# A change to a kernel

A Trainium2 kernel in raw Bass. Each change is traced through the code before it is run; then its result is given, and at the end why.

## The inputs

From the reference program:

~~~python
kernel_name = 'mk_adj_preln_d2_adj_r2_6b0c4a'
~~~

The reference program's inputs, by name, type and shape:

~~~text
x: float32 [16, 512, 128]
adj: int32 [16, 512, 512]
L0_gnn_weight: float32 [3, 128, 128]
L0_gnn_w_ih: float32 [384, 128]
L0_gnn_w_hh: float32 [384, 128]
L0_gnn_b_ih: float32 [384]
L0_gnn_b_hh: float32 [384]
L1_gnn_W: float32 [128, 128]
L1_gnn_a: float32 [1, 256]
~~~

## The kernel

This version passes the check below. Parts that the changes do not touch are left out, as marked.

~~~python
from contextlib import ExitStack
import concourse.bass as bass
from concourse import mybir
F32 = mybir.dt.float32
F32R = mybir.dt.float32r
BF16 = mybir.dt.bfloat16
I32 = mybir.dt.int32
ALU = mybir.AluOpType
ACT = mybir.ActivationFunctionType
P = 128
RING = 4
EPS = 1e-5
SLOPE = 0.2
NEG = -2.0 ** 53
def graph_block(nc, x, adj, inner, outer, out):
    B, _, C, D = x.shape
    N = C * P
    LAYERS = 3
    assert D == P and LAYERS == 3 and C == 4
    GA, GB = LAYERS, LAYERS + 1
    ITERATIONS = B + GB
    def on(i, place):
        return not isinstance(i, int) or 0 <= i - place < B
    def through(i, s):
        if isinstance(i, int):
            return sum(on(j, t) for j in range(i + 1) for t in (2, 1, 0) if j < i or t >= s)
        return i * 3 - s
    def before(i, s):
        return through(i, s) - on(i, s) if isinstance(i, int) else i * 3 - s - 1
    def steps_before(i, s):
        return not isinstance(i, int) or before(i, s) > 0
    def gru_done(i):
        return isinstance(i, int) and i == ITERATIONS - 2
    with ExitStack() as ctx:
        def sb(name, shape, dt=F32):
            return ctx.enter_context(nc.sbuf_tensor(name, shape, dt))
        def bank(name):
            return ctx.enter_context(nc.psum_tensor(name, [P, 512], F32))
        def sem(name):
            return ctx.enter_context(nc.semaphore(name))
        ident = sb("ident", [P, P])
        halves = sb("halves", [P, C])
        inner_in = sb("inner_in", [P, (LAYERS + 3) * D])
# ... lines 44 to 55 left out
        A_ring = sb("A_ring", [P, RING, C, N], F32R)
        neg_ring = sb("neg_ring", [P, RING, C, N], BF16)
        st1 = sb("st1", [P, C, 6])
        mv1 = sb("mv1", [P, C, 2])
        ve1 = sb("ve1", [P, C])
        rstd1 = sb("rstd1", [P, C])
        mr1 = sb("mr1", [P, C])
        off1 = sb("off1", [P, C])
        h0 = sb("h0", [P, C, D])
        nat_hi = [sb(f"nat_hi{s}", [P, C, D], F32R) for s in range(LAYERS)]
        nat_lo = [sb(f"nat_lo{s}", [P, C, D], F32R) for s in range(LAYERS)]
        hT = [sb(f"hT{s}", [P, N]) for s in range(LAYERS + 1)]
        hT_hi = [sb(f"hT_hi{s}", [P, N], F32R) for s in range(LAYERS)]
        hT_lo = [sb(f"hT_lo{s}", [P, N], F32R) for s in range(LAYERS)]
        agg_hi = sb("agg_hi", [P, N], F32R)
        agg_lo = sb("agg_lo", [P, N], F32R)
        hnb = sb("hnb", [P, N])
        tr = sb("tr", [P, N])
        tz = sb("tz", [P, N])
        gn = sb("gn", [P, N])
        rv = sb("rv", [P, N])
        npre = sb("npre", [P, N])
        kept = sb("kept", [P, N])
        fresh = sb("fresh", [P, N])
        x2 = sb("x2", [P, 2, C, D])
        st2 = sb("st2", [P, C, 6])
        mv2 = sb("mv2", [P, C, 2])
        ve2 = sb("ve2", [P, C])
        rstd2 = sb("rstd2", [P, C])
        x2c = sb("x2c", [P, C, D])
        h2n = sb("h2n", [P, C, D])
        h2T = sb("h2T", [P, N])
        hp = sb("hp", [P, 2, C, D + 2])
        g = sb("g", [P, 2, C, N])
        gmax = sb("gmax", [P, 2, C])
        top = sb("top", [P, C])
        ltop = sb("ltop", [P, C])
        nb1 = sb("nb1", [P, 2, C])
        nb2 = sb("nb2", [P, 2, C])
        e1 = sb("e1", [P, 2, N])
        e2 = sb("e2", [P, 2, N])
        prob = sb("prob", [P, C, N])
        psums = sb("psums", [P, 2, C])
        rsum = sb("rsum", [P, 2, C])
        probT = sb("probT", [P, 2, C, P])
        out_sb = sb("out_sb", [P, C, D])
        X, R, Z, HN, IN = (bank(n) for n in ("X", "R", "Z", "HN", "IN"))
        G0, G1, G2 = (bank(n) for n in ("G0", "G1", "G2"))
        inner_loaded, outer_loaded, stored = sem("inner_loaded"), sem("outer_loaded"), sem("stored")
        x_loaded = [sem(f"x_loaded{j}") for j in range(2)]
        adj_loaded = [sem(f"adj_loaded{j}") for j in range(2)]
        ident_zero, consts = sem("ident_zero"), sem("consts")
        bsum_done, bias_done = sem("bsum_done"), sem("bias_done")
        whh_hi_done, whh_lo_done = sem("whh_hi_done"), sem("whh_lo_done")
        wi_made = [sem(f"wi_made{l}") for l in range(LAYERS)]
        wi_hi_done = [sem(f"wi_hi_done{l}") for l in range(LAYERS)]
        wi_lo_done = [sem(f"wi_lo_done{l}") for l in range(LAYERS)]
        wa_made, wa_done = sem("wa_made"), sem("wa_done")
        mv1_done, eps1_done, rstd1_done = sem("mv1_done"), sem("eps1_done"), sem("rstd1_done")
        st1_done, mr1_done, off1_done, h0_done = (sem(n) for n in ("st1_done", "mr1_done", "off1_done", "h0_done"))
        A_done, neg_done = sem("A_done"), sem("neg_done")
        agg_mm, hn_mm, r_mm, z_mm, in_mm = (sem(n) for n in ("agg_mm", "hn_mm", "r_mm", "z_mm", "in_mm"))
        agg_hi_done, agg_lo_done = sem("agg_hi_done"), sem("agg_lo_done")
        hnb_done, tr_done, tz_done, gn_done = (sem(n) for n in ("hnb_done", "tr_done", "tz_done", "gn_done"))
        rv_done, npre_done, kept_done = sem("rv_done"), sem("npre_done"), sem("kept_done")
        fresh_done, h_done = sem("fresh_done"), sem("h_done")
        hi_done = [sem(f"hi_done{s}") for s in range(LAYERS)]
        lo_done = [sem(f"lo_done{s}") for s in range(LAYERS)]
        turned = [sem(f"turned{s}") for s in range(LAYERS)]
        nat_hi_done = [sem(f"nat_hi_done{s}") for s in range(LAYERS)]
        nat_lo_done = [sem(f"nat_lo_done{s}") for s in range(LAYERS)]
        hT0_done = sem("hT0_done")
        g_turned, x2_done, st2_done, mv2_done = (sem(n) for n in ("g_turned", "x2_done", "st2_done", "mv2_done"))
        eps2_done, rstd2_done, x2c_done, h2n_done = (sem(n) for n in ("eps2_done", "rstd2_done", "x2c_done", "h2n_done"))
        h2_turned, h2T_done, fj_mm, hp_mm = (sem(n) for n in ("h2_turned", "h2T_done", "fj_mm", "hp_mm"))
        hp_done, g_done, top_done, ltop_done, nb_done = (sem(n) for n in ("hp_done", "g_done", "top_done", "ltop_done", "nb_done"))
        exp_done, prob_done, prob_turned, probT_done = (sem(n) for n in ("exp_done", "prob_done", "prob_turned", "probT_done"))
        att_mm, rsum_done, out_done = sem("att_mm"), sem("rsum_done"), sem("out_done")
        block = ctx.enter_context(nc.Block())
        @block.sync
        def _(sp):
            sp.sem_inc(stored, 16)
            def load_weights():
                sp.dma_start(outer_in[:], outer).then_inc(outer_loaded, 16)
                sp.dma_start(inner_in[:], inner).then_inc(inner_loaded, 16)
            def load_x(i, k):
                if i >= RING:
                    sp.wait_ge(x2_done, i - GA)
                if i >= 2:
                    sp.wait_ge(x_loaded[i % 2], i // 2 * 16)
                sp.dma_start(x_ring[:, k], x[i]).then_inc(x_loaded[i % 2], 16)
            def load_adjacency(i, k):
                if i >= 2:
                    sp.wait_ge(A_done, i - 1)
                    sp.wait_ge(neg_done, i - 1)
                    sp.wait_ge(adj_loaded[i % 2], i // 2 * 16)
                sp.dma_start(adj_raw[:, k % 2], adj[i]).then_inc(adj_loaded[i % 2], 16)
            def store(j):
                sp.wait_ge(out_done, (j + 1) * C)
                sp.dma_start(out[j], out_sb[:]).then_inc(stored, 16)
            load_x(0, 0)
            load_adjacency(0, 0)
            load_weights()
            for i in range(1, ITERATIONS + 1):
                if on(i, 0):
                    load_x(i, i % RING)
                    load_adjacency(i, i % RING)
                if on(i, GB + 1):
                    store(i - (GB + 1))
            sp.wait_ge(stored, 16 * (B + 1))
        @block.gpsimd
        def _(pool):
            pool.memset(ident[:], 0.0).then_inc(ident_zero, 1)
            pool.memset(halves[:], -0.5)
            pool.wait_ge(ident_zero, 1)
            pool.affine_select(out=ident[:], in_=ident[:], compare_op=ALU.not_equal, fill=1.0, base=0,
                               pattern=[[-1, P]], channel_multiplier=1).then_inc(consts, 1)
            def norm_scale(i, k):
                if on(i, 0):
                    pool.wait_ge(mv1_done, (i + 1) * C)
                    if i > 0:
                        pool.wait_ge(h0_done, i * C)
                    pool.tensor_scalar(ve1[:], mv1[:, :, 1], EPS, 0.25, ALU.add, ALU.mult).then_inc(eps1_done, 1)
                    pool.wait_ge(eps1_done, i + 1)
                    pool.tensor_tensor(rstd1[:], ve1[:], halves[:], ALU.pow).then_inc(rstd1_done, 1)
                    pool.wait_ge(rstd1_done, i + 1)
                    pool.tensor_tensor(mr1[:], mv1[:, :, 0], rstd1[:], ALU.mult).then_inc(mr1_done, 1)
                    pool.wait_ge(mr1_done, i + 1)
                    pool.tensor_scalar(off1[:], mr1[:], -1.0, None, ALU.mult).then_inc(off1_done, 1)
            def natural_low0(i, k):
                if on(i, 0):
                    pool.wait_ge(nat_hi_done[0], i + 1)
                    pool.tensor_tensor(nat_lo[0][:], h0[:], nat_hi[0][:].bitcast(F32),
                                       ALU.subtract).then_inc(nat_lo_done[0], 1)
            def state_low(i, k, s):
                if on(i, max(s - 1, 0)):
                    if s == 0:
                        pool.wait_ge(hT0_done, i + 1)
                    pool.wait_ge(hi_done[s], i + 1 - max(s - 1, 0))
                    pool.tensor_tensor(hT_lo[s][:], hT[s][:], hT_hi[s][:].bitcast(F32), ALU.subtract).then_inc(lo_done[s], 1)
            def centre2(i, k):
                if on(i, GA):
                    pool.wait_ge(mv2_done, (i - (GA - 1)) * C)
                    pool.tensor_tensor(x2c[:], x2[:, k % 2], mv2[:, :, 0:1].broadcast_to([P, C, D]),
                                       ALU.subtract).then_inc(x2c_done, 1)
            def scale2(i, k):
                if on(i, GA):
                    pool.wait_ge(mv2_done, (i - (GA - 1)) * C)
                    pool.tensor_scalar(ve2[:], mv2[:, :, 1], EPS, None, ALU.add).then_inc(eps2_done, 1)
                    pool.wait_ge(eps2_done, i - (GA - 1))
                    pool.tensor_tensor(rstd2[:], ve2[:], halves[:], ALU.pow).then_inc(rstd2_done, 1)
            def normed2(i, k):
                if on(i, GA):
                    pool.wait_ge(x2c_done, i - (GA - 1))
                    pool.wait_ge(rstd2_done, i - (GA - 1))
                    pool.tensor_tensor(h2n[:], x2c[:], rstd2[:].rearrange("p (c o) -> p c o", o=1).broadcast_to([P, C, D]),
                                       ALU.mult).then_inc(h2n_done, 1)
            def full(i):
                natural_low0(i, i % RING)
                scale2(i, i % RING)
                centre2(i, i % RING)
                normed2(i, i % RING)
                norm_scale(i + 1, (i + 1) % RING)
                state_low(i, i % RING, 1)
# ... lines 220 to 260 left out
        def _(act):
            def wi_high(l):
                act.wait_ge(wi_made[l], 1)
                act.activation(wi_hi[:, l], (G0, G1, G2)[l][:, 0:3 * D], ACT.Identity, scale=0.5).then_inc(wi_hi_done[l], 1)
            def normed(i, k):
                if on(i, 0):
                    act.wait_ge(off1_done, i + 1)
                    for c in range(C):
                        act.activation(h0[:, c], x_ring[:, k, c], ACT.Relu, bias=off1[:, c:c + 1],
                                       scale=rstd1[:, c:c + 1]).then_inc(h0_done, 1)
            def natural_high0(i, k):
                if on(i, 0):
                    act.wait_ge(h0_done, (i + 1) * C)
                    act.copy(nat_hi[0][:], h0[:]).then_inc(nat_hi_done[0], 1)
            def first_state(i, k):
                if on(i, 0):
                    act.wait_ge(turned[0], i + 1)
                    act.copy(hT[0][:], X[:]).then_inc(hT0_done, 1)
            def first_state_high(i, k):
                if on(i, 0):
                    act.wait_ge(turned[0], i + 1)
                    act.copy(hT_hi[0][:], X[:]).then_inc(hi_done[0], 1)
            def state_high(i, k, s):
                if on(i, s - 1):
                    act.wait_ge(h_done, through(i, s - 1))
                    act.copy(hT_hi[s][:], hT[s][:]).then_inc(hi_done[s], 1)
            def natural_high(i, k, s):
                if on(i, 1):
                    act.wait_ge(turned[s], i)
                    act.copy(nat_hi[s][:], X[:]).then_inc(nat_hi_done[s], 1)
            def neighbours_high(i, k, s):
                if on(i, s):
                    act.wait_ge(agg_mm, through(i, s))
                    act.copy(agg_hi[:], X[:]).then_inc(agg_hi_done, 1)
            def own_candidate(i, k, s):
                if on(i, s):
                    act.wait_ge(hn_mm, through(i, s))
                    if steps_before(i, s):
                        act.wait_ge(rv_done, before(i, s))
                    if not steps_before(i, s):
                        act.wait_ge(bias_done, 1)
                    act.activation(hnb[:], HN[:], ACT.Identity, bias=bias[:, 2:3]).then_inc(hnb_done, 1)
            def reset_gate(i, k, s):
                if on(i, s):
                    act.wait_ge(r_mm, through(i, s))
                    if steps_before(i, s):
                        act.wait_ge(rv_done, before(i, s))
                    if not steps_before(i, s):
                        act.wait_ge(bias_done, 1)
                    act.activation(tr[:], R[:], ACT.Tanh, bias=bias[:, 0:1], scale=0.5).then_inc(tr_done, 1)
            def update_gate(i, k, s):
                if on(i, s):
                    act.wait_ge(z_mm, through(i, s))
                    if steps_before(i, s):
                        act.wait_ge(fresh_done, before(i, s))
                    if not steps_before(i, s):
                        act.wait_ge(bias_done, 1)
                    act.activation(tz[:], Z[:], ACT.Tanh, bias=bias[:, 1:2], scale=0.5).then_inc(tz_done, 1)
            def candidate(i, k, s):
                if on(i, s):
                    act.wait_ge(npre_done, through(i, s))
                    if steps_before(i, s):
                        act.wait_ge(h_done, before(i, s))
                    act.activation(gn[:], npre[:], ACT.Tanh, bias=vecs[:, 2:3]).then_inc(gn_done, 1)
            def attention_input(i, k):
                if on(i, GA):
                    act.wait_ge(h2_turned, i - (GA - 1))
                    act.activation(h2T[:], (Z if gru_done(i) else G0)[:], ACT.Relu).then_inc(h2T_done, 1)
            def values(i, k):
                if on(i, GA):
                    act.wait_ge(hp_mm, i - (GA - 1))
                    three_own, last_own = (X, IN) if gru_done(i) else (G1, G2)
                    act.copy(hp[:, k % 2, 0:C - 1], three_own[:, 0:(C - 1) * (D + 2)])
                    act.copy(hp[:, k % 2, C - 1], last_own[:, 0:D + 2]).then_inc(hp_done, 1)
            def exps(i, k, c):
                if on(i, GB):
                    if c == 0:
                        act.wait_ge(nb_done, (i - (GB - 1)) * 2)
                    if c >= 2:
                        act.wait_ge(prob_done, (i - GB) * C + (c - 1))
                    act.activation(e1[:, c % 2], g[:, k % 2, c], ACT.Exp, bias=nb1[:, k % 2, c:c + 1])
                    act.activation(e2[:, c % 2], g[:, k % 2, c], ACT.Exp, bias=nb2[:, k % 2, c:c + 1], scale=SLOPE).then_inc(exp_done, 1)
            def turned_prob(i, k, c):
                if on(i, GB):
                    act.wait_ge(prob_turned, (i - GB) * C + (c + 1))
                    act.copy(probT[:, c % 2], G1[:]).then_inc(probT_done, 1)
# ... lines 347 to 573 left out
        def _(dve):
            def whh_high():
                dve.wait_ge(outer_loaded, 16)
                dve.tensor_scalar(whh_hi[:, 0:2 * D], whhT[:, 0:2 * D], 0.5, None, ALU.mult)
                dve.tensor_scalar(whh_hi[:, 2 * D:], whhT[:, 2 * D:], 0.25, None, ALU.mult).then_inc(whh_hi_done, 1)
            def whh_low():
                dve.wait_ge(whh_hi_done, 1)
                dve.scalar_tensor_tensor(out=whh_lo[:, 0:2 * D], in0=whhT[:, 0:2 * D], scalar=0.5,
                                         in1=whh_hi[:, 0:2 * D].bitcast(F32), op0=ALU.mult, op1=ALU.subtract)
                dve.scalar_tensor_tensor(out=whh_lo[:, 2 * D:], in0=whhT[:, 2 * D:], scalar=0.25,
                                         in1=whh_hi[:, 2 * D:].bitcast(F32), op0=ALU.mult, op1=ALU.subtract).then_inc(whh_lo_done, 1)
            def biases():
                dve.wait_ge(outer_loaded, 16)
                dve.tensor_tensor(bsum[:], vecs[:, 0:3], vecs[:, 3:6], ALU.add).then_inc(bsum_done, 1)
                dve.tensor_scalar(bias[:, 2:3], vecs[:, 5:6], 0.5, None, ALU.mult)
                dve.wait_ge(bsum_done, 1)
                dve.tensor_scalar(bias[:, 0:2], bsum[:, 0:2], 0.5, None, ALU.mult).then_inc(bias_done, 1)
            def wi_low(l):
                dve.wait_ge(wi_hi_done[l], 1)
                dve.scalar_tensor_tensor(out=wi_lo[:, l], in0=(G0, G1, G2)[l][:, 0:3 * D], scalar=0.5, in1=wi_hi[:, l].bitcast(F32),
                                         op0=ALU.mult, op1=ALU.subtract).then_inc(wi_lo_done[l], 1)
            def attention_vectors():
                dve.wait_ge(wa_made, 1)
                dve.tensor_copy(wT[:, D:D + 2], Z[:, 0:2]).then_inc(wa_done, 1)
            def x_stats(i, k):
                if on(i, 0):
                    dve.wait_ge(x_loaded[i % 2], i // 2 * 16 + 16)
                    if i > 0:
                        dve.wait_ge(mv1_done, i * C)
                    for c in range(C):
                        dve.bn_stats(st1[:, c], x_ring[:, k, c]).then_inc(st1_done, 1)
            def x_mean(i, k):
                if on(i, 0):
                    dve.wait_ge(st1_done, (i + 1) * C)
                    if i > 0:
                        dve.wait_ge(mr1_done, i)
                    for c in range(C):
                        dve.bn_aggr(mv1[:, c], st1[:, c]).then_inc(mv1_done, 1)
            def natural_low0(i, k):
                if on(i, 0):
                    dve.wait_ge(nat_hi_done[0], i + 1)
                    dve.tensor_tensor(nat_lo[0][:], h0[:], nat_hi[0][:].bitcast(F32),
                                      ALU.subtract).then_inc(nat_lo_done[0], 1)
            def adjacency(i, k):
                if on(i, 0):
                    dve.wait_ge(adj_loaded[i % 2], i // 2 * 16 + 16)
                    dve.tensor_scalar(A_ring[:, k], adj_raw[:, k % 2], 0.0, None, ALU.not_equal).then_inc(A_done, 1)
            def mask(i, k):
                if on(i, 0):
                    dve.wait_ge(adj_loaded[i % 2], i // 2 * 16 + 16)
                    dve.tensor_scalar(neg_ring[:, k], adj_raw[:, k % 2], 0.0, NEG, ALU.is_le,
                                      ALU.mult).then_inc(neg_done, 1)
            def natural_high0(i, k):
                if on(i, 0):
                    dve.wait_ge(h0_done, (i + 1) * C)
                    dve.tensor_copy(nat_hi[0][:], h0[:]).then_inc(nat_hi_done[0], 1)
            def state_high(i, k, s):
                if on(i, s - 1):
                    dve.wait_ge(h_done, through(i, s - 1))
                    dve.tensor_copy(hT_hi[s][:], hT[s][:]).then_inc(hi_done[s], 1)
            def state_low(i, k, s):
                if on(i, max(s - 1, 0)):
                    if s == 0:
                        dve.wait_ge(hT0_done, i + 1)
                    dve.wait_ge(hi_done[s], i + 1 - max(s - 1, 0))
                    dve.tensor_tensor(hT_lo[s][:], hT[s][:], hT_hi[s][:].bitcast(F32), ALU.subtract).then_inc(lo_done[s], 1)
            def natural_low(i, k, s):
                if on(i, 1):
                    dve.wait_ge(nat_hi_done[s], i)
                    dve.tensor_tensor(nat_lo[s][:], X[:], nat_hi[s][:].bitcast(F32), ALU.subtract).then_inc(nat_lo_done[s], 1)
            def neighbours_low(i, k, s):
                if on(i, s):
                    dve.wait_ge(agg_hi_done, through(i, s))
                    dve.tensor_tensor(agg_lo[:], X[:], agg_hi[:].bitcast(F32), ALU.subtract).then_inc(agg_lo_done, 1)
            def reset(i, k, s):
                if on(i, s):
                    dve.wait_ge(tr_done, through(i, s))
                    dve.wait_ge(hnb_done, through(i, s))
                    if steps_before(i, s):
                        dve.wait_ge(npre_done, before(i, s))
                    dve.scalar_tensor_tensor(out=rv[:], in0=tr[:], scalar=1.0, in1=hnb[:], op0=ALU.add,
                                             op1=ALU.mult).then_inc(rv_done, 1)
            def before_tanh(i, k, s):
                if on(i, s):
                    dve.wait_ge(rv_done, through(i, s))
                    dve.wait_ge(in_mm, through(i, s))
                    if steps_before(i, s):
                        dve.wait_ge(gn_done, before(i, s))
                    dve.tensor_tensor(npre[:], rv[:], IN[:], ALU.add).then_inc(npre_done, 1)
            def keep(i, k, s):
                if on(i, s):
                    dve.wait_ge(tz_done, through(i, s))
                    if steps_before(i, s):
                        dve.wait_ge(h_done, before(i, s))
                    dve.scalar_tensor_tensor(out=kept[:], in0=tz[:], scalar=1.0, in1=hT[s][:], op0=ALU.add,
                                             op1=ALU.mult).then_inc(kept_done, 1)
            def renew(i, k, s):
                if on(i, s):
                    dve.wait_ge(gn_done, through(i, s))
                    dve.wait_ge(tz_done, through(i, s))
                    dve.scalar_tensor_tensor(out=fresh[:], in0=tz[:], scalar=-1.0, in1=gn[:], op0=ALU.add,
                                             op1=ALU.mult).then_inc(fresh_done, 1)
            def new_state(i, k, s):
                if on(i, s):
                    dve.wait_ge(fresh_done, through(i, s))
                    dve.wait_ge(kept_done, through(i, s))
                    if s == LAYERS - 1 and on(i, GA):
                        dve.wait_ge(g_turned, i - (GA - 1))
                    dve.scalar_tensor_tensor(out=hT[s + 1][:], in0=kept[:], scalar=0.5, in1=fresh[:], op0=ALU.mult,
                                             op1=ALU.subtract).then_inc(h_done, 1)
            def residual(i, k):
                if on(i, GA):
                    dve.wait_ge(g_turned, i - (GA - 1))
                    own = R if gru_done(i) else G0
                    if gru_done(i):
                        dve.wait_ge(out_done, (i - GB) * C)
                    dve.scalar_tensor_tensor(out=x2[:, k % 2], in0=own[:].rearrange("p (c d) -> p c d", c=C), scalar=0.5,
                                             in1=x_ring[:, (k + 1) % RING], op0=ALU.mult, op1=ALU.add).then_inc(x2_done, 1)
            def x2_stats(i, k):
                if on(i, GA):
                    dve.wait_ge(x2_done, i - (GA - 1))
                    for c in range(C):
                        dve.bn_stats(st2[:, c], x2[:, k % 2, c]).then_inc(st2_done, 1)
            def x2_mean(i, k):
                if on(i, GA):
                    dve.wait_ge(st2_done, (i - (GA - 1)) * C)
                    for c in range(C):
                        dve.bn_aggr(mv2[:, c], st2[:, c]).then_inc(mv2_done, 1)
            def scores(i, k):
                if on(i, GB):
                    dve.wait_ge(fj_mm, i - (GB - 1))
                    for c in range(C):
                        dve.tensor_tensor_reduce(out=g[:, k % 2, c], in0=G0[:], in1=neg_ring[:, k, c], scale=1.0,
                                                 scalar=-3.0e38, op0=ALU.add, op1=ALU.max,
                                                 accum_out=gmax[:, k % 2, c:c + 1]).then_inc(g_done, 1)
            def offsets(i, k):
                if on(i, GB):
                    dve.wait_ge(g_done, (i - (GB - 1)) * C)
                    dve.wait_ge(hp_done, i - (GB - 1))
                    dve.tensor_tensor(top[:], hp[:, (k + 1) % 2, :, D], gmax[:, k % 2], ALU.add).then_inc(top_done, 1)
                    dve.wait_ge(top_done, i - (GB - 1))
                    dve.scalar_tensor_tensor(out=ltop[:], in0=top[:], scalar=SLOPE, in1=top[:], op0=ALU.mult,
                                             op1=ALU.max).then_inc(ltop_done, 1)
                    dve.wait_ge(ltop_done, i - (GB - 1))
                    dve.tensor_tensor(nb1[:, k % 2], hp[:, (k + 1) % 2, :, D], ltop[:], ALU.subtract).then_inc(nb_done, 1)
                    dve.scalar_tensor_tensor(out=nb2[:, k % 2], in0=hp[:, (k + 1) % 2, :, D], scalar=SLOPE, in1=ltop[:], op0=ALU.mult,
                                             op1=ALU.subtract).then_inc(nb_done, 1)
            def probabilities(i, k, c):
                if on(i, GB):
                    dve.wait_ge(exp_done, (i - GB) * C + (c + 1))
                    dve.scalar_tensor_tensor(out=prob[:, c], in0=e1[:, c % 2], scalar=1.0, in1=e2[:, c % 2],
                                             op0=ALU.mult, op1=ALU.max, accum_out=psums[:, k % 2, c:c + 1]).then_inc(prob_done, 1)
            def output(i, k):
                if on(i, GB):
                    dve.wait_ge(prob_done, (i - (GB - 1)) * C)
                    dve.reciprocal(rsum[:, k % 2], psums[:, k % 2]).then_inc(rsum_done, 1)
                    dve.wait_ge(rsum_done, i - (GB - 1))
                    dve.wait_ge(att_mm, (i - (GB - 1)) * C)
                    dve.wait_ge(stored, (i - (GB - 1)) * 16)
                    for c in range(C):
                        dve.scalar_tensor_tensor(out=out_sb[:, c], in0=G2[:, c * D:(c + 1) * D], scalar=rsum[:, k % 2, c:c + 1],
                                                 in1=x2[:, (k + 1) % 2, c], op0=ALU.mult, op1=ALU.add).then_inc(out_done, 1)
            def full(i):
                new_state(i - 1, (i - 1) % RING, 0)
                neighbours_low(i, i % RING, 2)
                scores(i, i % RING)
                natural_low(i, i % RING, 1)
                offsets(i, i % RING)
                adjacency(i, i % RING)
                probabilities(i, i % RING, 0)
                reset(i, i % RING, 2)
                neighbours_low(i, i % RING, 1)
                probabilities(i, i % RING, 1)
                keep(i, i % RING, 2)
                before_tanh(i, i % RING, 2)
                probabilities(i, i % RING, 2)
# ... lines 750 to 1007 left out
        def _(pe):
            def busy():
                pe.wait_ge(consts, 1)
                for _ in range(24):
                    pe.matmul(IN[:, 0:P], ident[:], ident[:], start=True, stop=True)
            def make_wi(l):
                pe.wait_ge(inner_loaded, 16)
                pe.matmul((G0, G1, G2)[l][:, 0:3 * D], wlT[:, l * D:(l + 1) * D], wihT, start=True, stop=True).then_inc(wi_made[l], 1)
            def make_wa():
                pe.wait_ge(outer_loaded, 16)
                pe.matmul(Z[:, 0:2], w_in, vecs[:, 6:8], start=True, stop=True).then_inc(wa_made, 1)
            def three(acc, w_hi, w_lo, v_hi, v_lo, start, stop):
                pe.matmul(acc[:], w_lo, v_hi, start=start, stop=False)
                pe.matmul(acc[:], w_hi, v_lo, start=False, stop=False)
                return pe.matmul(acc[:], w_hi, v_hi, start=False, stop=stop)
            def neighbours(i, k, s):
                if on(i, s):
                    if s == 0:
                        pe.wait_ge(nat_lo_done[0], i + 1)
                        pe.wait_ge(A_done, i + 1)
                        pe.wait_ge(hT0_done, i + 1)
                        pe.wait_ge(hi_done[0], i + 1)
                    else:
                        pe.wait_ge(nat_lo_done[s], i - (s - 1))
                    for c in range(C):
                        for part in (nat_hi, nat_lo):
                            mm = pe.matmul(X[:], part[s][:, c], A_ring[:, (k - s) % RING, c],
                                           start=(c == 0 and part is nat_hi), stop=(c == C - 1 and part is nat_lo))
                    mm.then_inc(agg_mm, 1)
            def from_state(i, k, s, acc):
                if on(i, s):
                    j, used = (2, hnb_done) if acc is HN else (0, tr_done) if acc is R else (1, tz_done)
                    pe.wait_ge(lo_done[s], i - (s - 1 if s else -1))
                    pe.wait_ge(hi_done[s], i - (s - 1 if s else -1))
                    if not steps_before(i, s):
                        pe.wait_ge(whh_lo_done, 1)
                        if acc is Z:
                            pe.wait_ge(wa_done, 1)
                    if steps_before(i, s):
                        pe.wait_ge(used, before(i, s))
                    cols = slice(j * D, (j + 1) * D)
                    mm = three(acc, whh_hi[:, cols], whh_lo[:, cols], hT_hi[s][:], hT_lo[s][:], True, acc is HN)
                    if acc is HN:
                        mm.then_inc(hn_mm, 1)
            def from_neighbours(i, k, s, acc):
                if on(i, s):
                    j, done = (0, r_mm) if acc is R else (1, z_mm) if acc is Z else (2, in_mm)
                    pe.wait_ge(agg_lo_done, through(i, s))
                    if not on(i, s + 1):
                        pe.wait_ge(wi_lo_done[s], 1)
                    if acc is IN and steps_before(i, s):
                        pe.wait_ge(npre_done, before(i, s))
                    cols = slice(j * D, (j + 1) * D)
                    three(acc, wi_hi[:, s, cols], wi_lo[:, s, cols], agg_hi[:], agg_lo[:], acc is IN, True).then_inc(done, 1)
            def turn_input(i, k):
                if on(i, 0):
                    pe.wait_ge(h0_done, (i + 1) * C)
                    if through(i, 1) if isinstance(i, int) else True:
                        pe.wait_ge(agg_lo_done, through(i, 1))
                    for c in range(C):
                        mm = pe.transpose(X[:, c * P:(c + 1) * P], h0[:, c], ident[:])
                    mm.then_inc(turned[0], 1)
            def turn_state(i, k, s):
                if on(i, 1):
                    pe.wait_ge(h_done, through(i - 1, 0) if s == 1 else through(i, 1))
                    pe.wait_ge(agg_lo_done, through(i, 2) if s == 1 else through(i, 0))
                    for c in range(C):
                        mm = pe.transpose(X[:, c * P:(c + 1) * P], hT[s][:, c * P:(c + 1) * P], ident[:])
                    mm.then_inc(turned[s], 1)
            def turn_result(i, k):
                if on(i, GA):
                    pe.wait_ge(h_done, through(i - 1, 2))
                    if on(i, GB) and not gru_done(i):
                        pe.wait_ge(g_done, (i - (GB - 1)) * C)
                    own = R if gru_done(i) else G0
                    for c in range(C):
                        mm = pe.transpose(own[:, c * D:(c + 1) * D], hT[LAYERS][:, c * P:(c + 1) * P], ident[:])
                    mm.then_inc(g_turned, 1)
            def turn_normed(i, k):
                if on(i, GA):
                    pe.wait_ge(h2n_done, i - (GA - 1))
                    own = Z if gru_done(i) else G0
                    for c in range(C):
                        mm = pe.transpose(own[:, c * P:(c + 1) * P], h2n[:, c], ident[:])
                    mm.then_inc(h2_turned, 1)
            def project(i, k):
                if on(i, GA):
                    if on(i, GB) and not gru_done(i):
                        pe.wait_ge(out_done, (i - (GB - 1)) * C)
                        pe.wait_ge(probT_done, (i - (GB - 1)) * C)
                    pe.wait_ge(h2T_done, i - (GA - 1))
                    three_own, last_own = (X, IN) if gru_done(i) else (G1, G2)
                    for c in range(C):
                        own = three_own[:, c * (D + 2):(c + 1) * (D + 2)] if c < C - 1 else last_own[:, 0:D + 2]
                        mm = pe.matmul(own, h2T[:, c * P:(c + 1) * P], wT, start=True, stop=True)
                    mm.then_inc(hp_mm, 1)
            def neighbour_terms(i, k):
                if on(i, GB):
                    pe.wait_ge(hp_done, i - (GB - 1))
                    for c in range(C):
                        mm = pe.transpose(G0[:, c * P:(c + 1) * P], hp[:, (k + 1) % 2, c, D + 1:D + 2].broadcast_to([P, P]), ident[:])
                    mm.then_inc(fj_mm, 1)
            def turn_prob(i, k, c):
                if on(i, GB):
                    pe.wait_ge(prob_done, (i - GB) * C + (c + 1))
                    if c == 0:
                        pe.wait_ge(hp_done, i - (GB - 1))
                        if gru_done(i - 1):
                            pe.wait_ge(probT_done, (i - GB) * C)
                    else:
                        pe.wait_ge(probT_done, (i - GB) * C + c)
                    for j in range(C):
                        mm = pe.transpose(G1[:, j * P:(j + 1) * P], prob[:, c, j * P:(j + 1) * P], ident[:])
                    mm.then_inc(prob_turned, 1)
            def attend(i, k, c):
                if on(i, GB):
                    pe.wait_ge(probT_done, (i - GB) * C + (c + 1))
                    pe.wait_ge(hp_done, i - (GB - 1))
                    if gru_done(i - 1):
                        pe.wait_ge(out_done, (i - GB) * C)
                    for j in range(C):
                        mm = pe.matmul(G2[:, c * D:(c + 1) * D], probT[:, c % 2, j], hp[:, (k + 1) % 2, j, 0:D],
                                       start=(j == 0), stop=(j == C - 1))
                    mm.then_inc(att_mm, 1)
            def full(i):
                from_state(i - 1, (i - 1) % RING, 0, Z)
                from_neighbours(i - 1, (i - 1) % RING, 0, Z)
                neighbours(i, i % RING, 2)
                neighbour_terms(i, i % RING)
                from_state(i, i % RING, 2, HN)
                from_state(i, i % RING, 2, R)
                from_state(i, i % RING, 2, Z)
                from_neighbours(i, i % RING, 2, R)
                turn_state(i, i % RING, 1)
                from_neighbours(i, i % RING, 2, Z)
                from_neighbours(i, i % RING, 2, IN)
                turn_result(i, i % RING)
                neighbours(i, i % RING, 1)
                from_state(i, i % RING, 1, Z)
                from_state(i, i % RING, 1, R)
                turn_prob(i, i % RING, 0)
                from_state(i, i % RING, 1, HN)
                from_neighbours(i, i % RING, 1, Z)
                turn_prob(i, i % RING, 1)
                turn_input(i, i % RING)
                attend(i, i % RING, 0)
                from_neighbours(i, i % RING, 1, IN)
                from_neighbours(i, i % RING, 1, R)
                turn_prob(i, i % RING, 2)
                attend(i, i % RING, 1)
                neighbours(i, i % RING, 0)
                turn_prob(i, i % RING, 3)
                attend(i, i % RING, 2)
                from_state(i, i % RING, 0, R)
                from_state(i, i % RING, 0, HN)
                turn_normed(i, i % RING)
                attend(i, i % RING, 3)
                from_neighbours(i, i % RING, 0, R)
                turn_state(i, i % RING, 2)
                from_neighbours(i, i % RING, 0, IN)
                project(i, i % RING)
            busy()
            turn_input(0, 0)
            make_wi(2)
            make_wi(0)
            make_wi(1)
            neighbours(0, 0, 0)
            make_wa()
            from_state(0, 0, 0, R)
            from_state(0, 0, 0, HN)
            from_neighbours(0, 0, 0, R)
            from_neighbours(0, 0, 0, IN)
# ... lines 1180 to 1207 left out
            from_state(2, 2, 1, HN)
            from_state(2, 2, 1, Z)
            from_state(2, 2, 1, R)
            turn_input(2, 2)
            from_neighbours(2, 2, 1, R)
            from_neighbours(2, 2, 1, IN)
            from_neighbours(2, 2, 1, Z)
            turn_result(3, 3)
            neighbours(2, 2, 0)
            from_state(2, 2, 0, R)
            from_state(2, 2, 0, HN)
            from_neighbours(2, 2, 0, IN)
            turn_state(2, 2, 2)
            from_neighbours(2, 2, 0, R)
            from_state(2, 2, 0, Z)
            from_neighbours(2, 2, 0, Z)
            neighbours(3, 3, 2)
            from_state(3, 3, 2, R)
            from_state(3, 3, 2, Z)
            from_state(3, 3, 2, HN)
            turn_state(3, 3, 1)
            from_neighbours(3, 3, 2, Z)
            from_neighbours(3, 3, 2, R)
            from_neighbours(3, 3, 2, IN)
            neighbours(3, 3, 1)
            from_state(3, 3, 1, Z)
            from_state(3, 3, 1, HN)
            from_state(3, 3, 1, R)
            turn_input(3, 3)
            from_neighbours(3, 3, 1, Z)
            from_neighbours(3, 3, 1, R)
            from_neighbours(3, 3, 1, IN)
            neighbours(3, 3, 0)
            from_state(3, 3, 0, R)
            from_neighbours(3, 3, 0, R)
            from_state(3, 3, 0, HN)
            turn_state(3, 3, 2)
            from_neighbours(3, 3, 0, IN)
            turn_normed(3, 3)
            from_state(3, 3, 0, Z)
            project(3, 3)
            from_neighbours(3, 3, 0, Z)
            neighbours(4, 0, 2)
            neighbour_terms(4, 0)
            from_state(4, 0, 2, HN)
            from_state(4, 0, 2, R)
            from_state(4, 0, 2, Z)
            from_neighbours(4, 0, 2, R)
            turn_state(4, 0, 1)
            from_neighbours(4, 0, 2, Z)
            from_neighbours(4, 0, 2, IN)
            turn_result(4, 0)
            neighbours(4, 0, 1)
            from_state(4, 0, 1, Z)
            from_state(4, 0, 1, R)
            turn_prob(4, 0, 0)
            from_state(4, 0, 1, HN)
            from_neighbours(4, 0, 1, Z)
            turn_prob(4, 0, 1)
            turn_input(4, 0)
            attend(4, 0, 0)
            from_neighbours(4, 0, 1, IN)
            from_neighbours(4, 0, 1, R)
            turn_prob(4, 0, 2)
            attend(4, 0, 1)
            neighbours(4, 0, 0)
            turn_prob(4, 0, 3)
            attend(4, 0, 2)
            from_state(4, 0, 0, R)
            from_state(4, 0, 0, HN)
            turn_normed(4, 0)
            attend(4, 0, 3)
            from_neighbours(4, 0, 0, R)
            turn_state(4, 0, 2)
            from_neighbours(4, 0, 0, IN)
            project(4, 0)
            for i in range(5, 16):
                full(i)
            from_state(15, 3, 0, Z)
            from_neighbours(15, 3, 0, Z)
            neighbours(16, 0, 2)
            from_state(16, 0, 2, Z)
            neighbour_terms(16, 0)
            from_state(16, 0, 2, HN)
            from_neighbours(16, 0, 2, Z)
            turn_state(16, 0, 1)
            from_state(16, 0, 2, R)
            from_neighbours(16, 0, 2, R)
            turn_result(16, 0)
            from_state(16, 0, 1, HN)
            from_neighbours(16, 0, 2, IN)
            from_state(16, 0, 1, Z)
            turn_prob(16, 0, 0)
            neighbours(16, 0, 1)
            turn_prob(16, 0, 1)
            attend(16, 0, 0)
            from_state(16, 0, 1, R)
            turn_prob(16, 0, 2)
            attend(16, 0, 1)
            from_neighbours(16, 0, 1, R)
            from_neighbours(16, 0, 1, Z)
            from_neighbours(16, 0, 1, IN)
            turn_prob(16, 0, 3)
            attend(16, 0, 2)
            attend(16, 0, 3)
            turn_normed(16, 0)
            turn_state(16, 0, 2)
            project(16, 0)
            from_state(17, 1, 2, HN)
            neighbour_terms(17, 1)
            from_state(17, 1, 2, R)
            neighbours(17, 1, 2)
            from_state(17, 1, 2, Z)
            turn_result(17, 1)
            from_neighbours(17, 1, 2, IN)
            from_neighbours(17, 1, 2, R)
            turn_prob(17, 1, 0)
            from_neighbours(17, 1, 2, Z)
            attend(17, 1, 0)
            turn_prob(17, 1, 1)
            turn_prob(17, 1, 2)
            attend(17, 1, 1)
            turn_prob(17, 1, 3)
            attend(17, 1, 2)
            attend(17, 1, 3)
            turn_normed(17, 1)
            turn_result(18, 2)
            project(17, 1)
            neighbour_terms(18, 2)
            turn_normed(18, 2)
            project(18, 2)
            turn_prob(18, 2, 0)
            neighbour_terms(19, 3)
            attend(18, 2, 0)
            turn_prob(18, 2, 1)
            turn_prob(18, 2, 2)
            attend(18, 2, 1)
            turn_prob(18, 2, 3)
            attend(18, 2, 2)
            turn_prob(19, 3, 0)
            attend(18, 2, 3)
            turn_prob(19, 3, 1)
            attend(19, 3, 0)
            turn_prob(19, 3, 2)
            attend(19, 3, 1)
            turn_prob(19, 3, 3)
            attend(19, 3, 2)
            attend(19, 3, 3)
INPUTS = ["x", "adj", "L0_gnn_weight", "L0_gnn_w_ih", "L0_gnn_w_hh", "L0_gnn_b_ih", "L0_gnn_b_hh", "L1_gnn_W", "L1_gnn_a"]
def kernel(**inputs):
    import numpy as np
    import concourse.bacc as bacc
    from concourse.bass_utils import run_bass_kernel_spmd
    x, adj, weight, w_ih, w_hh, b_ih, b_hh, W, a = (np.asarray(inputs[name]) for name in INPUTS)
    B, N, D = x.shape
    C = N // P
    def by_partition(v):
        return np.ascontiguousarray(v.reshape(B, C, P, -1).transpose(0, 2, 1, 3))
    inner = np.concatenate([w_ih.T] + [w.T for w in weight], axis=1)
    vectors = np.concatenate([b_ih, b_hh, a[0]]).reshape(8, D).T
    outer = np.concatenate([w_hh.T, W.T, np.zeros((D, 2), W.dtype), W, vectors], axis=1)
    nc = bacc.Bacc("TRN2", target_bir_lowering=False, num_devices=1)
    arrays, args = {}, []
    for name, v in (("x", by_partition(x)), ("adj", by_partition(adj)), ("inner", inner), ("outer", outer)):
        v = np.ascontiguousarray(v)
        arrays[f"in_{name}"] = v
        args.append(nc.dram_tensor(f"in_{name}", v.shape, mybir.dt.from_np(v.dtype), kind="ExternalInput").ap())
    args.append(nc.dram_tensor("out_x", (B, P, C, D), F32, kind="ExternalOutput").ap())
    graph_block(nc, *args)
    result = run_bass_kernel_spmd(nc, [arrays], core_ids=[0]).results[0]["out_x"]
    return np.ascontiguousarray(result.reshape(B, P, C, D).transpose(0, 2, 1, 3).reshape(B, N, D))
~~~

## The check

Each version is built for the chip and then run in the instruction-level simulator with its race detector on. The run must end, and the outputs must be finite and agree with the reference within bounds. A version can fail by a data race, a semaphore race, a deadlock, NaN or inf, wrong values, a read of memory that it has not written, or a refusal by the build. The simulator fills memory that was never written with NaN and refuses most reads of bytes that still belong to an earlier tile. The race detector takes semaphore waits and drains, with what follows from them, as order. Queue order serves between TensorE's matmuls and transposes, except in the row-tile case below; on another engine it does not order a compute instruction's write after an earlier compute instruction's read, whatever the distance. It also counts as data races, when nothing orders them, two engines on one PSUM bank and 32-partition quadrant, reads included; two matmuls from different row tiles of one tiling mode into one bank and quadrant; and two Pool instructions in which different Q7 cores both read or both write the same 16 partitions, the cores being counted from each operand's start partition. A wait on an engine's compute instruction covers its earlier compute instructions. Most reads of SBUF or PSUM bytes last written under another tensor's name are refused, padding included.

## Change 1, to the kernel above

~~~diff
--- before.py
+++ after.py
@@ -99,6 +99,8 @@
         rsum = sb("rsum", [P, 2, C])
         probT = sb("probT", [P, 2, C, P])
         out_sb = sb("out_sb", [P, C, D])
+        fj = sb("fj", [P, N])
+        row = nc.dram_tensor("row", (C, P), F32, kind="Internal").ap()
         X, R, Z, HN, IN = (bank(n) for n in ("X", "R", "Z", "HN", "IN"))
         G0, G1, G2 = (bank(n) for n in ("G0", "G1", "G2"))
         inner_loaded, outer_loaded, stored = sem("inner_loaded"), sem("outer_loaded"), sem("stored")
@@ -127,7 +129,8 @@
         hT0_done = sem("hT0_done")
         g_turned, x2_done, st2_done, mv2_done = (sem(n) for n in ("g_turned", "x2_done", "st2_done", "mv2_done"))
         eps2_done, rstd2_done, x2c_done, h2n_done = (sem(n) for n in ("eps2_done", "rstd2_done", "x2c_done", "h2n_done"))
-        h2_turned, h2T_done, fj_mm, hp_mm = (sem(n) for n in ("h2_turned", "h2T_done", "fj_mm", "hp_mm"))
+        h2_turned, h2T_done, hp_mm = (sem(n) for n in ("h2_turned", "h2T_done", "hp_mm"))
+        row_stored, row_loaded = sem("row_stored"), sem("row_loaded")
         hp_done, g_done, top_done, ltop_done, nb_done = (sem(n) for n in ("hp_done", "g_done", "top_done", "ltop_done", "nb_done"))
         exp_done, prob_done, prob_turned, probT_done = (sem(n) for n in ("exp_done", "prob_done", "prob_turned", "probT_done"))
         att_mm, rsum_done, out_done = sem("att_mm"), sem("rsum_done"), sem("out_done")
@@ -153,6 +156,17 @@
             def store(j):
                 sp.wait_ge(out_done, (j + 1) * C)
                 sp.dma_start(out[j], out_sb[:]).then_inc(stored, 16)
+            def neighbour_row(i, k):
+                if on(i, GB):
+                    sp.wait_ge(hp_done, i - (GB - 1))
+                    if on(i - 1, GB):
+                        sp.wait_ge(row_loaded, (i - GB) * 16)
+                    sp.dma_start(row.rearrange("c p -> p c"), hp[:, (k + 1) % 2, :, D + 1],
+                                 allow_slow_non_contiguous=True).then_inc(row_stored, 16)
+                    sp.wait_ge(row_stored, (i - (GB - 1)) * 16)
+                    if on(i - 1, GB):
+                        sp.wait_ge(g_done, (i - GB) * C)
+                    sp.dma_start(fj[:], row.rearrange("c p -> (c p)").partition_broadcast(P)).then_inc(row_loaded, 16)
             load_x(0, 0)
             load_adjacency(0, 0)
             load_weights()
@@ -162,6 +176,7 @@
                     load_adjacency(i, i % RING)
                 if on(i, GB + 1):
                     store(i - (GB + 1))
+                neighbour_row(i, i % RING)
             sp.wait_ge(stored, 16 * (B + 1))
         @block.gpsimd
         def _(pool):
@@ -701,9 +716,9 @@
                         dve.bn_aggr(mv2[:, c], st2[:, c]).then_inc(mv2_done, 1)
             def scores(i, k):
                 if on(i, GB):
-                    dve.wait_ge(fj_mm, i - (GB - 1))
+                    dve.wait_ge(row_loaded, (i - (GB - 1)) * 16)
                     for c in range(C):
-                        dve.tensor_tensor_reduce(out=g[:, k % 2, c], in0=G0[:], in1=neg_ring[:, k, c], scale=1.0,
+                        dve.tensor_tensor_reduce(out=g[:, k % 2, c], in0=fj[:], in1=neg_ring[:, k, c], scale=1.0,
                                                  scalar=-3.0e38, op0=ALU.add, op1=ALU.max,
                                                  accum_out=gmax[:, k % 2, c:c + 1]).then_inc(g_done, 1)
             def offsets(i, k):
@@ -1077,8 +1092,6 @@
             def turn_result(i, k):
                 if on(i, GA):
                     pe.wait_ge(h_done, through(i - 1, 2))
-                    if on(i, GB) and not gru_done(i):
-                        pe.wait_ge(g_done, (i - (GB - 1)) * C)
                     own = R if gru_done(i) else G0
                     for c in range(C):
                         mm = pe.transpose(own[:, c * D:(c + 1) * D], hT[LAYERS][:, c * P:(c + 1) * P], ident[:])
@@ -1101,12 +1114,6 @@
                         own = three_own[:, c * (D + 2):(c + 1) * (D + 2)] if c < C - 1 else last_own[:, 0:D + 2]
                         mm = pe.matmul(own, h2T[:, c * P:(c + 1) * P], wT, start=True, stop=True)
                     mm.then_inc(hp_mm, 1)
-            def neighbour_terms(i, k):
-                if on(i, GB):
-                    pe.wait_ge(hp_done, i - (GB - 1))
-                    for c in range(C):
-                        mm = pe.transpose(G0[:, c * P:(c + 1) * P], hp[:, (k + 1) % 2, c, D + 1:D + 2].broadcast_to([P, P]), ident[:])
-                    mm.then_inc(fj_mm, 1)
             def turn_prob(i, k, c):
                 if on(i, GB):
                     pe.wait_ge(prob_done, (i - GB) * C + (c + 1))
@@ -1133,7 +1140,6 @@
                 from_state(i - 1, (i - 1) % RING, 0, Z)
                 from_neighbours(i - 1, (i - 1) % RING, 0, Z)
                 neighbours(i, i % RING, 2)
-                neighbour_terms(i, i % RING)
                 from_state(i, i % RING, 2, HN)
                 from_state(i, i % RING, 2, R)
                 from_state(i, i % RING, 2, Z)
@@ -1248,7 +1254,6 @@
             project(3, 3)
             from_neighbours(3, 3, 0, Z)
             neighbours(4, 0, 2)
-            neighbour_terms(4, 0)
             from_state(4, 0, 2, HN)
             from_state(4, 0, 2, R)
             from_state(4, 0, 2, Z)
@@ -1287,7 +1292,6 @@
             from_neighbours(15, 3, 0, Z)
             neighbours(16, 0, 2)
             from_state(16, 0, 2, Z)
-            neighbour_terms(16, 0)
             from_state(16, 0, 2, HN)
             from_neighbours(16, 0, 2, Z)
             turn_state(16, 0, 1)
@@ -1314,7 +1318,6 @@
             turn_state(16, 0, 2)
             project(16, 0)
             from_state(17, 1, 2, HN)
-            neighbour_terms(17, 1)
             from_state(17, 1, 2, R)
             neighbours(17, 1, 2)
             from_state(17, 1, 2, Z)
@@ -1333,11 +1336,9 @@
             turn_normed(17, 1)
             turn_result(18, 2)
             project(17, 1)
-            neighbour_terms(18, 2)
             turn_normed(18, 2)
             project(18, 2)
             turn_prob(18, 2, 0)
-            neighbour_terms(19, 3)
             attend(18, 2, 0)
             turn_prob(18, 2, 1)
             turn_prob(18, 2, 2)
~~~

### Trace

1. Hunks in order.
   - Allocation: adds `fj` in SBUF ([P, 512] F32, 2 KiB per partition) and DRAM tensor `row` (C, P).
   - Semaphores: `fj_mm` goes; `row_stored` and `row_loaded` come.
   - Sync queue: new `neighbour_row(i, k)`, which stores a column of `hp` to `row` and loads `row` broadcast into `fj`. It is called last in each trip, after `store`.
   - `scores`: waits `row_loaded`, reads `fj` in place of bank G0.
   - `turn_result`: loses its `g_done` wait.
   - `neighbour_terms`: definition and all calls removed; with it goes PE's `hp_done` wait at that place.

2. Sizes. The hand-written PE schedule ends with iteration 19, the last `turn_input` that can be on is at 15, and `turn_result(18, 2)` sits ahead of `project(17, 1)`. So B = 16, ITERATIONS = 20, and `gru_done` holds at i = 18. `neighbour_row` is on for i = 4 to 19.

3. Are shapes and values right? The source `hp[:, (k + 1) % 2, :, D + 1]` is [128, 4] with step 130; the destination `row.rearrange("c p -> p c")` is [128, 4] with strides 1 and 128. The load gives `fj[m, c*128+p] = hp[p, c, D+1]`. The old transpose of a broadcast column gave the same in G0. At i = 4, k = 0 reads half 1, and `values(3)` with k = 3 wrote half 1. The Trainium skill's DMA page says a non-contiguous last dim costs a descriptor per element; 512 elements are far below 65,535 per engine. The page does not name the keyword `allow_slow_non_contiguous`. Nothing printed makes it illegal.

4. Space. Printed tensors plus a reckoning of the left-out weights and rings come to roughly 197 KiB before `fj`; 2 KiB more stays several KiB below the 208 KiB usable. The exact total cannot be formed, since allocations are left out.

5. Are `row` and `fj` ordered? Trip i = 4: wait `hp_done` 1, store, wait `row_stored` 16, load giving `row_loaded` 16. Trip i = 5: wait `row_loaded` 16 before rewriting `row`, `row_stored` 32, then `g_done` 4, which is all of `scores(4)`, before rewriting `fj`. Trip 19: `hp_done` 16, `row_loaded` 240, `row_stored` 256, `g_done` 60, then `row_loaded` reaches 256. One DMA per semaphore is in flight, so no wait can be met by a mixture. The DMA page's rule to wait for the full increment is kept.

6. Can `values` overwrite the `hp` half while the store still reads it? `values(i+2)` follows `project(i+2)`, which waits for `output(i+2)`; that lies after `scores(i+1)`, hence after `row_loaded` and `row_stored` of trip i+1. At i+2 = 18 the `out_done` wait is absent from `project`, but `residual(18)` waits `out_done` 56, which is `output(17)`, and `project(18)` depends on it through `h2n` and `h2T`. Ordered.

7. What did the removed PE waits protect? G0's last reader before `turn_result(i)` is now `attention_input(i-1)`. `project(i-1)` waits `h2T_done` and precedes `turn_result(i)` on PE for i up to 17; at 18 `turn_result` writes R. G1 and G2 are rewritten by `turn_prob` and `attend`, which have their own `hp_done` waits. No PSUM hazard opens.

8. Can the sync queue block itself? In trip i the order is `load_x(i)`, `load_adjacency(i)`, `store(i - 5)`, `neighbour_row(i)`. `store(j)` waits `out_done` (j+1)*4, so in trip i it needs (i-4)*4, which is `output(i-1)`. Thus `fj` for iteration i is now loaded only after `output(i-1)`. Does `output(i-1)` ever need something of iteration i's scores?

9. Middle trip, i = 10: `store(5)` needs `out_done` 24, which is `output(9)`. `output(9)` needs `att_mm` 24, from `attend(9, ., 3)`. In `full(9)` that stands before `project(9)`, with no `turn_prob(10, ...)` ahead of it. In the passing code `project(9)` waited for `output(9)` and `scores(10)` waited behind `project(9)`, so the vector queue must have had `output(9)` first. No cycle here. That argument uses the `out_done` wait in `project`, which `not gru_done(i)` drops at i = 18, so the tail needs its own walk.

10. Last busy trip, i = 19.
    - SP: `store(14)` waits `out_done` 60 before `neighbour_row(19, 3)` is reached.
    - `out_done` 57 to 60 come only from `output(18)`, which first waits `att_mm` (18-3)*4 = 60.
    - The 60th increment is `attend(18, 2, 3)`. On PE the order is `attend(18, 2, 2)`, `turn_prob(19, 3, 0)`, `attend(18, 2, 3)`.
    - `turn_prob(19, 3, 0)` waits `prob_done` (19-4)*4+1 = 61. Iterations 4 to 18 give 60, so an increment of iteration 19 is required.
    - `probabilities(19, 3, 0)` waits `exp_done` 61; again iterations up to 18 give 60. `exps(19, 3, 0)` waits `nb_done` 32, of which iterations up to 18 give 30.
    - `offsets(19, 3)` waits `g_done` 64; iterations up to 18 give 60, so `scores(19, 3)` must run.
    - `scores(19, 3)` waits `row_loaded` 256. Trips 4 to 18 give 240; the last 16 come from the load in `neighbour_row(19, 3)`, behind `store(14)` on SP.

11. Does any line break this ring? The PE page has matmuls in program order; only LDWEIGHTS is pulled ahead, so `attend(18, 2, 3)` cannot pass the blocked `turn_prob`. SP runs its waits in order. The vector and scalar tails are left out, yet the count argument does not need their order, except that `exps(19, 3, 0)` must stand ahead of `exps(19, 3, 1)`, which has no wait of its own. Formerly `scores(19)` needed only `neighbour_terms(19, 3)`, placed on PE before the attends of 18, so no store stood in the way.

12. Weighing. Data order, counts and values hold through trip 18. The tail ring `store(14)` → `output(18)` → `attend(18, 2, 3)` → `turn_prob(19, 3, 0)` → `scores(19)` → `neighbour_row(19)` → `store(14)` closes on every schedule. The forecast is that the run stops in a deadlock during iteration 19, with the last outputs never stored.

Verdict before the run: it deadlocks (chance of passing: 3 in 100).

### Result

The version deadlocked.

~~~text
DeadlockException: Deadlock detected!
simulate(): machine quiescent with 27 timeline(s) still parked — deadlock:
  core 0 I-1950: parked on SemWait { wait: SyncWait { sync_type: semaphore, id: 185, ant_name: Some("prob_turned"), wait_mode: sem_ge_imm, wait_value: Some(59), wait_reg: None }, receive_overhead_ns: 8 }
  core 0 I-272: parked on SemWait { wait: SyncWait { sync_type: semaphore, id: 189, ant_name: Some("out_done"), wait_mode: sem_ge_imm, wait_value: Some(60), wait_reg: None }, receive_overhead_ns: 0 }
  core 0 I-3982: parked on SemWait { wait: SyncWait { sync_type: semaphore, id: 177, ant_name: Some("row_loaded"), wait_mode: sem_ge_imm, wait_value: Some(256), wait_reg: None }, receive_overhead_ns: 7 }
[cut]
~~~

## Trying a fix

Step 10 found the ring: `out_done` 60 is `store(14)`, `row_loaded` 256 is `scores(19)`. `prob_turned` 59 is `turned_prob(18, 2, 2)`, so the stop comes before `turn_prob(19, 3, 0)`, likely because `scores(19)` precedes `probabilities(18, 2, 2)`. The message is cut. The row must go before the store.

~~~diff
--- before.py
+++ after.py
@@ -175,7 +175,7 @@
                     load_x(i, i % RING)
                     load_adjacency(i, i % RING)
+                neighbour_row(i, i % RING)
                 if on(i, GB + 1):
                     store(i - (GB + 1))
-                neighbour_row(i, i % RING)
             sp.wait_ge(stored, 16 * (B + 1))
         @block.gpsimd
~~~

In trip 19 the row needs only `hp_done` 16, earlier row counts and `g_done` 60, none behind `store(14)`. The new risk is a late store: `store(i - 5)` now follows `values(i - 1)` and `scores(i - 1)`. Its first dependant is `output(i)`, while `output(i - 1)` needs only `store(i - 6)`, so no ring opens. Counts and space stay. A data race hidden by the stop remains possible, though steps 5 to 7 hold. Chance of passing: 90 in 100.

The patched version passed the check.

The pass confirms that issuing `neighbour_row` before `store` removes the fault; it does not confirm the guess about the left-out vector tail, and the patched version was not run on a chip. The fault is cured. It gives up the store's freedom from the row's waits. "Earlier row counts" is short by one: `row_stored` 256 comes from trip 19's own first DMA. Swapping trip 19 alone would also break the ring, untried.

## Why change 1 failed

A wait holds back everything behind it on its queue; this follows from the code. In the first kernel `neighbour_terms(19, 3)` stood on TensorE ahead of the attends of iteration 18, and no store stood before it, so the terms never depended on `output(18)`. A chip would hang too (not run); the Trainium skill's page on debugging hangs lists unsatisfiable semaphore waits as a cause.

The trace in hindsight. Steps 8 and 10 decided it: the place of `store(14)` in the sync queue, then the counts 60, 61, 32, 64 and 256, which all recount correctly.

The ring of step 10 is in the printed code and would close whatever the vector order, but the run stopped sooner, before TensorE had got as far as `turn_prob(19, 3, 0)`. The vector tail likely closes a shorter ring, through the same store and the same row.

Step 4's 197 KiB rested on left-out allocations. The patched version's pass settles, for the checker, the doubts about space, operand legality, values and the removed `g_done` wait.

To carry over. When a producer moves from one engine's queue to another, list the waits already standing before it in the new queue, and trace, through the first, steady and last iterations alike (here it was the last), whether any of them needs work that depends on that producer or is queued behind its consumer.
